# A change to a kernel

A Trainium2 kernel in raw Bass. Each change is traced through the code before it is run; then its result is given, and at the end why.

## The inputs

From the reference program:

~~~python
kernel_name = 'mk_cond_resid_d2_seqx_r4_2a4fdc'
~~~

The reference program's inputs, by name, type and shape:

~~~text
x: float32 [2, 1024, 256]
itok_B_0_2: int32 [2]
itok_B_0_15: int32 [2]
L0_cond_expert_wi: float32 [4, 256, 1024]
L0_cond_expert_wo: float32 [4, 1024, 256]
L0_cond_share_wi: float32 [3, 256, 1024]
L0_cond_share_wo: float32 [3, 1024, 256]
L0_cond_gate_vecs: float32 [3, 4]
L0_cond_gate_w1: float32 [1024, 256]
L0_cond_gate_w2: float32 [256, 4]
L1_cond_fc1_w: float32 [1024, 256]
L1_cond_fc1_b: float32 [1024]
L1_cond_fc2_w: float32 [192, 1024]
L1_cond_fc2_b: float32 [192]
L1_cond_experts_w: float32 [16, 64, 1024]
L1_cond_experts_b: float32 [16, 64]
~~~

## The kernel

This version passes the check below. Parts that the changes do not touch are left out, as marked.

~~~python
import concourse.bass as bass
from concourse import mybir
from contextlib import ExitStack
def residual_moe_program(nc, x, itok_gate, itok_part, expert_wi, expert_wo, share_wi, share_wo, gate_vecs,
                         gate_w1, gate_w2, fc1_w, fc1_b, fc2_w, fc2_b, experts_w, experts_b, out):
    f32 = mybir.dt.float32
    f32r = mybir.dt.float32r
    i32 = mybir.dt.int32
    ALU = mybir.AluOpType
    ACT = mybir.ActivationFunctionType
    AX = mybir.AxisListType
    P = 128
    B, S, D = x.shape
    F = share_wi.shape[2]
    SHARED = fc2_w.shape[0]
    NSH = share_wi.shape[0]
    NE = expert_wi.shape[0]
    NPART = experts_w.shape[0]
    T = 512
    TB = S // T
    DK = D // P
    NF = F // P
    J = NF // 2
    SHARPNESS = 10.0
    REST = SHARED - P
    Q = 32
# ... lines 27 to 31 left out
    NP = len(PASSES)
    NS = J * NP
    FIRST_PASS = [0, 2, 4, 5, 6, 8, 9, 10]
    NSETS = len(FIRST_PASS)
# ... lines 36 to 40 left out
    X_B11, X_B21, X_B22, X_T1, X_T2, X_T3, X_T4 = range(7)
    PRODUCTS = {"P1": (W_A11, X_B11, 0, True, False), "P2": (W_A12, X_B21, 0, False, True),
                "P6": (W_S2, X_T2, 1, True, True), "P7": (W_S3, X_T3, 1, True, False),
                "P4": (W_A22, X_T4, 1, False, True), "P5": (W_S1, X_T1, 2, True, False),
                "P3": (W_S4, X_B22, 2, False, True)}
    ORDER = ["P1", "P6", "P2", "P7", "P5", "P4", "P3"]
    BLOCK = {"11": (1, 0), "12": (1, 1), "21": (0, 0), "22": (0, 1)}
    USED = ["11", "21", "22", "12"]
# ... lines 49 to 57 stand in the diff
    POOL_LOW = L1_STEP + 1
    def made_of(s):
        return ["11", "22", "21", "12"] if s else USED
    def up_count(s, name):
        return 4 + len(ORDER) * (s - 1) + ORDER.index(name) + 1 if s else 1 + USED.index(name)
# ... lines 63 to 77 left out
    with ctx:
        def sb(name, shape, dt=f32):
            return ctx.enter_context(nc.sbuf_tensor(name, shape, dt))
        def sem(name):
            return ctx.enter_context(nc.semaphore(name))
        stage_up = sb("stage_up", [P, J, 8, P])
        stage_dn = sb("stage_dn", [P, NF, D])
        wu_hi = sb("wu_hi", [P, J, 7, P], f32r)
        wu_lo = sb("wu_lo", [P, J, 7, P], f32r)
        wd_hi = sb("wd_hi", [P, NF, D], f32r)
        wd_lo = sb("wd_lo", [P, NF, D], f32r)
# ... lines 89 to 94 stand in the diff
        u2 = sb("u2", [P, T])
        u3 = sb("u3", [P, T])
        c22 = sb("c22", [P, T])
        c21 = sb("c21", [P, T])
        c12 = sb("c12", [P, T])
        mix = sb("mix", [P, B * TB, DK, T])
        spill = sb("spill", [P, 2 * DK, T])
        back = sb("back", [P, 4, T])
        gw1 = sb("gw1", [P, (1 + NSH) * DK, D])
        gw2 = sb("gw2", [P, DK, 4])
        ident = sb("ident", [P, P])
        zeros = sb("zeros", [P, P])
# ... lines 107 to 126 left out
        held = nc.dram_tensor("held_share", [NSH, B, TB, P, DK * T], f32, kind="Internal").ap()
        held_x = nc.dram_tensor("held_x", [B, TB * DK, P, T], f32, kind="Internal").ap()
# ... lines 129 to 131 left out
        nat_x = mix[:, :, :, :].rearrange("p t k n -> p t (k n)").rearrange("p t (j d) -> p t j d", d=D)
# ... lines 133 to 142 left out
        T_HOME = [one, one, [x_raw[:, :]] + one[:3], two]
# ... lines 144 to 147 left out
        def x_of(q, op):
            b11, b21, _, b22 = x_home(q)
            t1, t2, t3, t4 = T_HOME[q]
# ... lines 151 to 155 left out
        up_ps = [bank(f"up_ps{i}") for i in range(3)]
        out_ps = [[bank(f"out_ps{t}{k}") for k in range(DK)] for t in range(TB)]
        aux_ps = bank("aux_ps")
        x_loaded = [sem(f"x_loaded{t}") for t in range(2 * TB)]
        x_blocks = [sem(f"x_blocks{t}") for t in range(TB)]
        up_loaded = [sem(f"up_loaded{j}") for j in range(J)]
        dn_loaded = [sem(f"dn_loaded{j}") for j in range(J)]
# ... lines 163 to 168 left out
        gw_loaded = sem("gw_loaded")
        bias_loaded = sem("bias_loaded")
# ... lines 171 to 177 stand in the diff
        x_turned = sem("x_turned")
        x_back = sem("x_back")
        raw_kept = sem("raw_kept")
        t_made = [sem(f"t_made{q}") for q in range(4)]
        xhi_done = [sem(f"xhi_done{q}") for q in range(4)]
        x_ready = [sem(f"x_ready{q}") for q in range(4)]
        x_ready_pool = [sem(f"x_ready_pool{q}") for q in range(4)]
        first_x_hi = sem("first_x_hi")
        first_x = sem("first_x")
        w_sums = sem("w_sums")
        first_hi = sem("first_hi")
# ... lines 189 to 195 left out
        up_done = sem("up_done")
# ... lines 197 to 222 left out
        UP_SPLIT = {J * (FIRST_PASS[m] - 1) + 1 + j: (m, j) for m in range(1, NSETS) for j in range(J)}
# ... lines 224 to 235 left out
        def _(sp):
            def load_pair(j, wi, wo):
                cols = slice(2 * j * P, (2 * j + 2) * P)
                for k in range(DK):
                    sp.dma_start(stage_up[:, j, 2 * k:2 * k + 2, :],
                                 wi[k * P:(k + 1) * P, cols].rearrange("p (f c) -> p f c", c=P))\
                        .then_inc(up_loaded[j], 16)
            def load_pair_down(j, wi, wo):
                cols = slice(2 * j * P, (2 * j + 2) * P)
                sp.dma_start(stage_dn[:, 2 * j:2 * j + 2, :], wo[cols, :].rearrange("(f p) d -> p f d", p=P))\
                    .then_inc(dn_loaded[j], 16)
            x_rows = x.rearrange("b (n p) d -> p (b n) d", p=P)
            for t in range(TB):
# ... lines 249 to 257 stand in the diff
                    for q in range(NQ):
                        dst = mix[q * Q:(q + 1) * Q, TB + t, k, :].rearrange("i (j c) -> i j c", c=Q)
                        sp.dma_start(dst, src[:, :, k, q, :]).then_inc(x_blocks[t], 16)
            for t in range(TB):
# ... lines 262 to 286 left out
            def source(m):
                p = FIRST_PASS[m]
                _, b, kind, i = PASSES[p]
                if kind == "share":
                    return share_wi[i], share_wo[i]
# ... lines 292 to 298 stand in the diff
                dn = back[:, 1, :].rearrange("p (f d c) -> p f d c", f=2, c=Q)
                rows = back[:, 1, :].rearrange("p (f d c) -> p f d c", f=NF, c=Q)
                wide = slice(2 * j * P, (2 * j + 2) * P)
                for q in range(NQ):
                    part = slice(q * Q, (q + 1) * Q)
                    if j == J:
                        src = experts_w[bass.ds(e_idx[1], 1), :, :]\
                            .rearrange("a (d i) (f q c) -> i (a d) f q c", i=Q, q=NQ, c=Q)
                        for d in range(DJ - SJ):
                            sp.dma_start(rows[part, :, d, :], src[:, d, :, q, :]).then_inc(raw_in[1], 16)
# ... lines 309 to 318 left out
            def keep_turned(j):
                sp.wait_ge(turned, 2 * j + (2 if j < J else 1))
                if j < J:
                    sp.dma_start(held_up[j], back[:, 2, :]).then_inc(turned_out[0], 16)
                    sp.dma_start(held_dn[j], back[:, 3, :]).then_inc(turned_out[1], 16)
                else:
                    sp.dma_start(held_rows, back[:, 3, :]).then_inc(turned_out[1], 16)
            def load_turned(j):
                sp.wait_ge(turned_out[0], 16 * J)
                for k in range(DK):
                    sp.dma_start(half(j, 0)[:, k * 2 * P:(k + 1) * 2 * P], held_up[j, :, k * 2 * P:(k + 1) * 2 * P])\
                        .then_inc(up_loaded[j], 16)
            def load_turned_down(j):
                sp.wait_ge(turned_out[1], 16 * (J + 1))
                sp.dma_start(stage_dn[:, 2 * j:2 * j + 2, :], held_dn[j].rearrange("p (f d) -> p f d", f=2))\
                    .then_inc(dn_loaded[j], 16)
            def load_rows():
# ... lines 336 to 348 stand in the diff
                if b == 0 and o == 0:
                    sp.wait_ge(held_out[0], 16 * 5)
                    sp.wait_ge(held_out[1], 16 * 5)
                    sp.wait_ge(x_out[1], 16)
# ... lines 353 to 363 left out
                elif o == 2:
                    sp.wait_ge(x_ready_pool[2], len(LOW_POOL[2]))
                    sp.wait_ge(x_ready[2], len(LOW_DVE[2]))
                else:
                    sp.wait_ge(wu_ready, set_count(L1_SET, 3))
                for i in [2, 3, 0, 1]:
                    src = held[i, b, t, :, k * T:(k + 1) * T] if i < NSH else held_x[b, block]
                    sp.dma_start(MIX_HOME[b][o][i], src).then_inc(held_in[4 * b + o], 16)
# ... lines 372 to 384 left out
            for it in range(NS):
                p, j = divmod(it, J)
# ... lines 387 to 392 stand in the diff
                    sp.wait_ge(wd_ready, dn_count(0, 0))
                    load_pair_down(0, *source(1))
                if it - 1 in UP_SPLIT and UP_SPLIT[it - 1][0] < L1_SET:
                    m, n = UP_SPLIT[it - 1]
# ... lines 397 to 401 left out
                if it - 1 in DN_SPLIT and DN_SPLIT[it - 1][0] < L1_SET:
                    m, n = DN_SPLIT[it - 1]
                    sp.wait_ge(wd_ready, dn_count(m, n))
                    if m + 1 < L1_SET:
# ... lines 406 to 413 stand in the diff
                    load_raw(RAW_AT.index(it))
                if it == 28:
# ... lines 416 to 440 left out
        def _(pool):
            def weight_sums(m, j):
                a21, a11, a22, a12, s1, s2, s3, s4 = (stage_up[:, j, i, :] for i in range(8))
                before = 4 * (set_count(m, j) - 1)
                pool.wait_ge(up_loaded[j], 32 * (m + 1))
                pool.tensor_tensor(s1, a21, a22, ALU.add).then_inc(w_sums, 1)
                pool.tensor_tensor(s3, a11, a21, ALU.subtract).then_inc(w_sums, 1)
                pool.wait_ge(w_sums, before + 1)
                pool.tensor_tensor(s2, s1, a11, ALU.subtract).then_inc(w_sums, 1)
                pool.wait_ge(w_sums, before + 3)
                pool.tensor_tensor(s4, a12, s2, ALU.subtract).then_inc(w_sums, 1)
            def up_low(m, j):
                pool.wait_ge(wu_hi_done, set_count(m, j))
                pool.tensor_tensor(wu_lo[:, j, :, :], stage_up[:, j, 1:8, :], wu_hi[:, j, :, :].bitcast(f32),
                                   ALU.subtract).then_inc(wu_ready, 1)
            def down_low(m, j):
                fs = slice(2 * j, 2 * j + 2)
                pool.wait_ge(wd_hi_done, dn_count(m, j))
                pool.tensor_tensor(wd_lo[:, fs, :], stage_dn[:, fs, :], wd_hi[:, fs, :].bitcast(f32),
                                   ALU.subtract).then_inc(wd_ready, 1)
            def rows_low(j):
                fs = slice(2 * j, 2 * j + 2)
                pool.wait_ge(rows_hi_done, j + 1)
                pool.tensor_tensor(wd_lo[:, fs, SHARED:D], rows_v[:, fs, :], wd_hi[:, fs, SHARED:D].bitcast(f32),
                                   ALU.subtract).then_inc(rows_ready, 1)
            def x_sum(q, op):
                b11, b21, b12, b22 = x_home(q)
                t1, t2, t3, t4 = T_HOME[q]
                if q == 1:
# ... lines 470 to 477 stand in the diff
                    pool.wait_ge(mix_step, max(mixed(q, 2), mixed(q, 3)))
                    if q == 2:
                        pool.wait_ge(mix_step, 4)
                if op in (X_T2, X_T4):
                    pool.wait_ge(t_made[q], 1 if op == X_T2 else 2)
                dst, a, b = {X_T1: (t1, b12, b11), X_T2: (t2, b22, t1), X_T3: (t3, b22, b12), X_T4: (t4, b21, t2)}[op]
                pool.tensor_tensor(dst, a, b, ALU.subtract).then_inc(t_made[q], 1)
            def x_low(q, op):
# ... lines 486 to 497 stand in the diff
                pool.tensor_tensor(third, third, whole, ALU.add).then_inc(part_done, 1)
            def last_low(s):
                n = ring(s, "12")
                pool.wait_ge(hi_done, made_count(s, "12"))
                pool.tensor_tensor(hid_lo[:, n, :], c12[:, :], hid_hi[:, n, :].bitcast(f32), ALU.subtract)\
                    .then_inc(hid_pool, 1)
            pool.memset(zeros[:, :], 0.0).then_inc(zeros_made, 1)
            pool.memset(ones[:, :], 1.0).then_inc(ident_made, 1)
            pool.memset(ident[:, :], 0.0).then_inc(ident_made, 1)
            pool.wait_ge(ident_made, 2)
# ... lines 508 to 515 stand in the diff
                if it >= POOL_LOW:
                    last_low(it)
                if it in UP_SPLIT:
                    if UP_SPLIT[it][0]:
                        weight_sums(*UP_SPLIT[it])
                    up_low(*UP_SPLIT[it])
                if it in DN_SPLIT:
                    down_low(*DN_SPLIT[it])
                if it in ROWS_SPLIT:
                    rows_low(ROWS_SPLIT[it])
                if it == 1:
                    for op in (X_T1, X_T2, X_T3, X_T4):
                        x_sum(1, op)
# ... lines 529 to 536 stand in the diff
                    x_low(2, X_B11)
                if it == 32:
                    x_low(2, X_B21)
                if it == 34:
                    x_sum(2, X_T1)
# ... lines 542 to 565 left out
        def _(pe):
            def product(ps, hi_w, lo_w, hi_m, lo_m, start, stop):
                pe.matmul(ps, hi_w, hi_m, start=start, stop=False, skip_group_check=True)
                pe.matmul(ps, hi_w, lo_m, start=False, stop=False, skip_group_check=True)
                return pe.matmul(ps, lo_w, hi_m, start=False, stop=stop, skip_group_check=True)
            def wait_x(q, op):
                if op in LOW_DVE[q]:
# ... lines 573 to 593 stand in the diff
                p, j = divmod(s, J)
                m, b, _, _ = PASSES[p]
                w, op, n, start, stop = PRODUCTS[name]
                if name == "P1":
                    if p == FIRST_PASS[m] or p == 1 and j == 0:
                        pe.wait_ge(wu_ready, set_count(m, j))
                    pe.wait_ge(hid_ready, low_count(s - 1, "11"))
                if name == "P6":
                    if s == 1:
                        pe.wait_ge(hid_ready, low_count(0, "21"))
                    else:
                        pe.wait_ge(sum_done, sum_count(s - 1, "21"))
                if name == "P5":
                    if s == 1:
                        pe.wait_ge(hid_ready, low_count(0, "22"))
                    else:
                        pe.wait_ge(sum_done, sum_count(s - 1, "12"))
                if name == "P2":
                    pe.wait_ge(p1_saved, s)
                if name == "P7":
                    pe.wait_ge(sum_done, sum_count(s, "U2"))
                if name == "P4":
                    pe.wait_ge(sum_done, sum_count(s, "U3"))
                if name == "P3":
                    pe.wait_ge(sum_done, sum_count(s, "22"))
                if s in X_STEP:
                    wait_x(X_STEP.index(s), op)
                product(up_ps[n][:, :], wu_hi[:, j, w, :], wu_lo[:, j, w, :], x_hi[:, b, op, :], x_lo[:, b, op, :],
                        start, stop).then_inc(up_done, 1)
            def down(s, blk, k):
                if s < 0:
                    return
                p, j = divmod(s, J)
                m = PASSES[p][0]
                c, t = BLOCK[blk]
                f = 2 * j + c
                if k == 0:
                    if blk == "11":
                        if p == FIRST_PASS[m]:
                            pe.wait_ge(wd_ready, dn_count(m, j))
                        if p == ROWS_PASS:
                            pe.wait_ge(rows_ready, j + 1)
                    if blk == "12" and s >= POOL_LOW:
                        pe.wait_ge(hid_pool, s - POOL_LOW + 1)
                    else:
# ... lines 639 to 646 stand in the diff
                stop = j == J - 1 and blk in ("21", "12")
                mm = product(out_ps[t][k][:, :], wd_hi[:, f, cols], wd_lo[:, f, cols], hid_hi[:, n, :],
# ... lines 649 to 654 stand in the diff
                up(it + 1, "P1")
                down(it, "21", 0)
                down(it, "21", 1)
                up(it + 1, "P6")
                down(it, "22", 0)
                up(it + 1, "P2")
                down(it, "22", 1)
                up(it + 1, "P7")
                up(it + 1, "P5")
                down(it, "12", 0)
# ... lines 665 to 677 stand in the diff
                if b or n:
                    pe.wait_ge(y_rows, 4 * b + n)
                else:
                    pe.wait_ge(gate_exp_done, B)
                for j in range(T // P):
                    cols = slice(j * P, (j + 1) * P)
                    mm = pe.transpose(aux_ps[:, cols], mix[:, TB * b + t, k, cols], ident[:, :])
                mm.then_inc(y_turned, 1)
            def gate_first(b):
# ... lines 687 to 689 left out
                for half in range(DK):
                    mm = pe.matmul(aux_ps[:, half * P:(half + 1) * P], gate_part[:, b, half * P:(half + 1) * P],
                                   ones[:, :], start=True, stop=True)
                mm.then_inc(gate_up, 1)
            def gate_second(b):
# ... lines 695 to 697 left out
                for half in range(DK):
                    mm = pe.matmul(aux_ps[:, 0:4], gate_hid[:, half, :], gw2[:, half, :],
                                   start=(half == 0), stop=(half == DK - 1))
                mm.then_inc(gate_logits, 1)
            def warm(n):
# ... lines 703 to 720 stand in the diff
                up(it + 1, "P1")
                if it == 40:
                    gate_second(1)
                down(it, "11", 0)
# ... lines 725 to 752 left out
                down(it, "12", 1)
            for n in range(1, 4):
                turn_y(1, n)
# ... lines 756 to 767 stand in the diff
                    act.wait_ge(sum_done, sum_count(s - 1, "U2"))
                if s > L1_STEP:
                    act.wait_ge(hid_ready, low_count(s - 1, "11"))
                act.copy(p1_copy[:, :], up_ps[0][:, :]).then_inc(p1_saved, 1)
            def high(s, blk):
                c, _ = BLOCK[blk]
                f = 2 * (s % J) + c
                if s == 0:
                    act.wait_ge(up_done, up_count(0, blk))
                    src = [up_ps[0], up_ps[1], up_ps[2], aux_ps][USED.index(blk)][:, :]
                elif blk == "11":
                    act.wait_ge(up_done, up_count(s, "P2"))
                    src = up_ps[0][:, :]
                else:
                    act.wait_ge(sum_done, sum_count(s, blk))
                    src = {"22": c22, "21": c21, "12": c12}[blk][:, :]
                if s >= L1_STEP:
                    g = s - L1_STEP
                    if blk == "11":
                        act.wait_ge(sum_done, sum_count(s, "U2"))
                        dst = p1_copy[:, :]
                    else:
                        dst = src
                    if g == 0 and blk == "11":
                        act.wait_ge(bias_loaded, 16 * (1 + 3 * B))
                    act.activation(dst, src, ACT.Gelu, bias=b1[:, f:f + 1]).then_inc(gelu_done, 1)
                    act.wait_ge(gelu_done, 4 * g + made_of(s).index(blk) + 1)
                    src = dst
                n = made_count(s, blk) - 1 - RING
                if n >= 0:
                    act.wait_ge(down_done, used_count(n // 4, made_of(n // 4)[n % 4]))
                dst = hid_hi[:, ring(s, blk), :]
                if s < L1_STEP:
                    act.activation(dst, src, ACT.Relu).then_inc(hi_done, 1)
                else:
                    act.copy(dst, src).then_inc(hi_done, 1)
# ... lines 804 to 810 left out
            def down_high(m, j):
                fs = slice(2 * j, 2 * j + 2)
                act.wait_ge(dn_loaded[j], 16 * (m + 1))
                if m:
                    act.wait_ge(down_done, used_count(J * (FIRST_PASS[m] - 1) + j, "12"))
                act.copy(wd_hi[:, fs, :], stage_dn[:, fs, :]).then_inc(wd_hi_done, 1)
# ... lines 817 to 822 left out
            def x_highs(q, *ops):
                for op in ops:
                    if op in (X_T1, X_T2, X_T3, X_T4):
                        act.wait_ge(t_made[q], 1 + [X_T1, X_T2, X_T3, X_T4].index(op))
                    elif q == 1:
                        act.wait_ge(x_back, 4)
                        act.wait_ge(up_done, 4)
                    else:
                        act.wait_ge(mix_step, mixed(q, {X_B11: 0, X_B21: 1, X_B22: 3}[op]))
                    act.copy(x_hi[:, X_BATCH[q], op, :], x_of(q, op)).then_inc(xhi_done[q], 1)
# ... lines 833 to 837 left out
            def take_out(p, t):
# ... lines 839 to 841 left out
                if kind == "share":
                    if p:
                        act.wait_ge(held_out[t], 16 * (2 * i + b))
                    else:
                        act.wait_ge(x_ready[1], len(LOW_DVE[1]))
                        act.wait_ge(x_ready_pool[1], len(LOW_POOL[1]))
                        act.wait_ge(x_out[1], 16)
# ... lines 849 to 851 left out
                    for k in range(DK):
                        op = act.copy(spill[:, DK * t + k, :], out_ps[t][k][:, :])
# ... lines 854 to 859 stand in the diff
                op.then_inc(out_taken[t], 1)
            def y_copy(b, n):
                t, k = divmod(n, DK)
                if b == 0 and n == 0:
                    act.wait_ge(wu_ready, set_count(L1_SET, J - 1))
                    act.wait_ge(x_ready[3], len(LOW_DVE[3]))
                    act.wait_ge(x_ready_pool[3], len(LOW_POOL[3]))
                    act.wait_ge(mix_step, 4 * B)
                act.wait_ge(y_turned, 4 * b + n + 1)
                act.copy(nat_y[:, TB * b + t, :, k * P:(k + 1) * P],
                         aux_ps[:, :].rearrange("p (j c) -> p j c", c=P)).then_inc(y_rows, 1)
# ... lines 871 to 874 left out
            def gate_relu(b):
                act.wait_ge(gate_up, b + 1)
                act.activation(gate_hid[:, :, :].rearrange("p k n -> p (k n)"), aux_ps[:, 0:DK * P], ACT.Relu)\
                    .then_inc(gate_hid_done, 1)
            def first_high(n):
                t, k = divmod(n, DK)
# ... lines 881 to 902 stand in the diff
                if s < NS:
                    save_p1(s)
# ... lines 905 to 944 left out
                if s < NS:
                    high(s, "22")
                if it in (45, 46):
                    y_copy(0, 2 * (it - 45))
                if s < NS:
                    high(s, "21")
                if it == 1:
                    x_highs(1, X_B11, X_B21, X_B22)
                if it == 2:
                    x_highs(1, X_T3, X_T4)
                if it == 28:
                    exp_of_logits(0)
                if it == 30:
                    x_highs(2, X_B11)
                if it == 32:
                    x_highs(2, X_B21)
# ... lines 961 to 977 left out
        def _(dve):
            def total(s, name):
                if name == "U2":
# ... lines 981 to 984 left out
                    out_, ps, other = u2, up_ps[1], p1_copy
                elif name == "U3":
                    dve.wait_ge(up_done, up_count(s, "P7"))
                    dve.wait_ge(sum_done, sum_count(s, "U2"))
                    out_, ps, other = u3, up_ps[1], u2
                elif name == "22":
                    dve.wait_ge(up_done, up_count(s, "P5"))
                    dve.wait_ge(sum_done, sum_count(s, "U3"))
                    out_, ps, other = c22, up_ps[2], u3
                elif name == "21":
                    dve.wait_ge(up_done, up_count(s, "P4"))
                    out_, ps, other = c21, up_ps[1], u2
                else:
# ... lines 998 to 1000 left out
                    out_, ps, other = c12, up_ps[2], u2
                dve.tensor_tensor(out_[:, :], ps[:, :], other[:, :], ALU.add).then_inc(sum_done, 1)
            def low(s, blk):
                dve.wait_ge(hi_done, made_count(s, blk))
                n = ring(s, blk)
                hi = hid_hi[:, n, :].bitcast(f32)
                if s < L1_STEP:
                    src = {"11": up_ps[0], "22": c22, "21": c21, "12": c12}[blk]
                    if s == 0:
                        src = [up_ps[0], up_ps[1], up_ps[2], aux_ps][USED.index(blk)]
                    dve.scalar_tensor_tensor(out=hid_lo[:, n, :], in0=src[:, :], scalar=0.0, in1=hi, op0=ALU.max,
                                             op1=ALU.subtract).then_inc(hid_ready, 1)
                else:
                    src = {"11": p1_copy, "22": c22, "21": c21, "12": c12}[blk]
                    dve.tensor_tensor(hid_lo[:, n, :], src[:, :], hi, ALU.subtract).then_inc(hid_ready, 1)
            def take_out(p, t):
# ... lines 1017 to 1021 left out
                for k in range(DK):
                    dst = mix[:, TB * b + t, k, :]
# ... lines 1024 to 1097 left out
            def mixture(b, o, *steps):
# ... lines 1099 to 1102 left out
                for step in steps:
# ... lines 1104 to 1108 left out
                    elif step == 1:
# ... lines 1110 to 1115 left out
                        dve.scalar_tensor_tensor(out=at, in0=at, scalar=gate[:, b, 0:1], in1=s2, op0=ALU.mult,
                                                 op1=ALU.add).then_inc(mix_part, 1)
                    elif step == 2:
                        dve.wait_ge(mix_part, 2 * n + 1 + b)
                        dve.scalar_tensor_tensor(out=at, in0=s0, scalar=gate[:, b, 1:2], in1=at, op0=ALU.mult,
                                                 op1=ALU.add).then_inc(mix_part, 1)
                    else:
                        dve.wait_ge(mix_part, 2 * n + 2 + b)
                        dve.scalar_tensor_tensor(out=at, in0=s1, scalar=gate[:, b, 2:3], in1=at, op0=ALU.mult,
                                                 op1=ALU.add).then_inc(mix_step, 1)
            def x_lows(q, *ops):
                for op in ops:
                    dve.wait_ge(xhi_done[q], X_MADE[q].index(op) + 1)
                    dve.tensor_tensor(x_lo[:, X_BATCH[q], op, :], x_of(q, op), x_hi[:, X_BATCH[q], op, :].bitcast(f32),
                                      ALU.subtract).then_inc(x_ready[q], 1)
            def first_low(n):
# ... lines 1132 to 1153 stand in the diff
                dve.transpose(spill[:, DK * t + k, :], mix[:, TB + t, k, :]).then_inc(x_back, 1)
            def turn(j):
                if j:
                    dve.wait_ge(turned_out[0], 16 * min(j, J))
                    dve.wait_ge(turned_out[1], 16 * j)
                if j < J:
                    dve.wait_ge(raw_in[0], 16 * NQ * DK * (j + 1))
                    dve.transpose(back[:, 2, :], back[:, 0, :]).then_inc(turned, 1)
                    dve.wait_ge(raw_in[1], 16 * NQ * 4 * (j + 1))
# ... lines 1163 to 1184 stand in the diff
                if j == 0 and p - 1 in (5, 10):
                    take_out(p - 1, 1)
# ... lines 1187 to 1206 left out
                if it == 41:
                    mixture(1, 1, 1, 2)
# ... lines 1209 to 1214 stand in the diff
                    if s >= L1_STEP:
                        low(s, "11")
                if it == 39:
                    token()
                    gate_terms(9)
                if s < NS:
# ... lines 1221 to 1224 left out
                    mixture(1, 1, 3)
                if it == 42:
                    mixture(1, 3, 2)
                if s < NS:
                    low(s, "22")
                if j == J - 1 and PASSES[p][2] in ("second", "last") and p != 10:
                    take_out(p, 0)
                if s < NS:
                    total(s, "12")
                if it == 28:
                    gate_maximum(0)
                if s < NS:
                    low(s, "21")
                if it == 28:
                    gate_softmax(0)
                if j == 0 and p - 1 in GATE_PASSES[0] + GATE_PASSES[1] and p - 1 not in (6, 9):
                    gate_terms(p - 1)
                if it == 0:
                    for t in range(TB):
# ... lines 1244 to 1252 stand in the diff
                    x_lows(2, X_T3, X_T4)
                if it == 40:
# ... lines 1255 to 1282 left out
~~~

## The check

Each version is built for the chip and then run in the instruction-level simulator with its race detector on. The run must end, and the outputs must be finite and agree with the reference within bounds. A version can fail by a data race, a semaphore race, a deadlock, NaN or inf, wrong values, a read of memory that it has not written, or a refusal by the build. The simulator fills memory that was never written with NaN and refuses most reads of bytes that still belong to an earlier tile.

## Change 1, to the kernel above

~~~diff
--- before.py
+++ after.py
@@ -49,9 +49,9 @@
     SUMS = ["U2", "U3", "22", "21", "12"]
     RING = 5
     X_BATCH = [0, 1, 0, 1]
-    X_MADE = [[X_T1, X_T2, X_T3, X_T4], [X_B11, X_B21, X_B22, X_T2, X_T1, X_T3, X_T4],
+    X_MADE = [[X_T2, X_T3, X_T1, X_T4], [X_B11, X_B21, X_B22, X_T2, X_T1, X_T3, X_T4],
               [X_B11, X_B21, X_T1, X_B22, X_T2, X_T3, X_T4], [X_B11, X_T1, X_B22, X_T2, X_T3, X_B21, X_T4]]
-    LOW_DVE = [[X_T1, X_T2, X_T3, X_T4], [X_B11, X_B21, X_B22, X_T2, X_T1], [X_T3, X_T4], [X_T2, X_T3, X_B21]]
+    LOW_DVE = [[X_T2, X_T3, X_T1, X_T4], [X_B11, X_B21, X_B22, X_T2, X_T1], [X_T3, X_T4], [X_T2, X_T3, X_B21]]
     LOW_POOL = [[], [X_T3, X_T4], [X_B11, X_B21, X_T1, X_B22, X_T2],
                 [X_B11, X_T1, X_B22, X_T4]]
     X_STEP = [1, J, L1_STEP, L1_STEP + J]
@@ -89,6 +89,7 @@
         x_hi = sb("x_hi", [P, B, 7, T], f32r)
         x_lo = sb("x_lo", [P, B, 7, T], f32r)
         x_raw = sb("x_raw", [P, T])
+        table = sb("table", [P, 1])
         hid_hi = sb("hid_hi", [P, RING, T], f32r)
         hid_lo = sb("hid_lo", [P, RING, T], f32r)
         p1_copy = sb("p1_copy", [P, T])
@@ -171,7 +172,6 @@
         out_stored = sem("out_stored")
         held_out = [sem(f"held_out{t}") for t in range(TB)]
         held_in = [sem(f"held_in{i}") for i in range(8)]
-        x_kept = sem("x_kept")
         x_out = [sem(f"x_out{b}") for b in range(B)]
         zeros_made = sem("zeros_made")
         ident_made = sem("ident_made")
@@ -249,9 +249,12 @@
                 for h in range(2):
                     sp.dma_start(nat_x[:, t, 2 * h:2 * h + 2, :], x_rows[:, 4 * t + 2 * h:4 * t + 2 * h + 2, :])\
                         .then_inc(x_loaded[2 * t + h], 16)
-            for j in range(1, J):
+            load_pair(1, share_wi[0], share_wo[0])
+            load_pair_down(0, share_wi[0], share_wo[0])
+            for j in range(2, J):
                 load_pair(j, share_wi[0], share_wo[0])
-                load_pair_down(j, share_wi[0], share_wo[0])
+                load_pair_down(j - 1, share_wi[0], share_wo[0])
+            load_pair_down(J - 1, share_wi[0], share_wo[0])
             def load_x(t):
                 src = x[1, t * T:(t + 1) * T, :].rearrange("(j i) (k q c) -> i j k q c", i=Q, k=DK, q=NQ)
                 for k in range(DK):
@@ -292,7 +295,7 @@
                 return expert(["first", "second"].index(kind), b)
             def load_raw(j):
                 if j == 0:
-                    sp.wait_ge(x_out[0], 16 * 4)
+                    sp.wait_ge(x_out[0], 16)
                 else:
                     sp.wait_ge(turned, 2 * j)
                 up = back[:, 0, :].rearrange("p (k n c) -> p k n c", k=DK, c=Q)
@@ -336,13 +339,9 @@
                 sp.wait_ge(wd_ready, dn_count(L1_SET, 0))
                 sp.dma_start(rows_v, held_rows.rearrange("p (f c) -> p f c", f=NF)).then_inc(rows_in, 16)
             def keep_x(b):
-                if b:
-                    sp.wait_ge(x_back, 4)
-                    sp.dma_start(held_x[1].rearrange("n p t -> p n t"), spill[:, :, :]).then_inc(x_out[1], 16)
-                else:
-                    sp.wait_ge(x_kept, 3)
-                    for i, src in enumerate([back[:, 0, :], back[:, 1, :], x_raw[:, :], back[:, 2, :]]):
-                        sp.dma_start(held_x[0, i], src).then_inc(x_out[0], 16)
+                sp.wait_ge(x_back if b else raw_kept, 4)
+                src = spill[:, :, :] if b else mix[:, 0:TB, :, :].rearrange("p t k n -> p (t k) n")
+                sp.dma_start(held_x[b].rearrange("n p t -> p n t"), src).then_inc(x_out[b], 16)
             def load_back(b, o):
                 block = MIX_ORDER[b][o]
                 t, k = divmod(block, DK)
@@ -387,6 +386,7 @@
                 if j == 0 and p and PASSES[p - 1][2] == "share":
                     hold(p - 1, 1)
                 if it == 1:
+                    keep_x(0)
                     keep_x(1)
                     sp.wait_ge(wu_ready, set_count(0, 1))
                     load_pair(1, *source(1))
@@ -406,8 +406,6 @@
                         load_pair_down(n, *source(m + 1))
                     else:
                         load_turned_down(n)
-                if it == 7:
-                    keep_x(0)
                 if it in KEEP_AT:
                     keep_turned(KEEP_AT.index(it))
                 if it in RAW_AT:
@@ -470,8 +468,6 @@
                     pool.wait_ge(x_back, 4)
                 elif op == X_T1:
                     pool.wait_ge(mix_step, max(mixed(q, 0), mixed(q, 2)))
-                    if q == 2:
-                        pool.wait_ge(x_out[0], 16 * 4)
                 elif op == X_T4:
                     pool.wait_ge(mix_step, mixed(q, 1))
                 else:
@@ -486,12 +482,6 @@
                 pool.wait_ge(xhi_done[q], X_MADE[q].index(op) + 1)
                 pool.tensor_tensor(x_lo[:, X_BATCH[q], op, :], x_of(q, op), x_hi[:, X_BATCH[q], op, :].bitcast(f32),
                                    ALU.subtract).then_inc(x_ready_pool[q], 1)
-            def x_as_whole():
-                pool.wait_ge(x_ready_pool[1], len(LOW_POOL[1]))
-                pool.wait_ge(x_ready[1], len(LOW_DVE[1]))
-                for n, op in enumerate([X_B11, X_B21, X_B22]):
-                    pool.tensor_tensor(back[:, n, :], x_hi[:, 0, op, :].bitcast(f32), x_lo[:, 0, op, :].bitcast(f32),
-                                       ALU.add).then_inc(x_kept, 1)
             def mixture(b, o):
                 _, _, third, whole = MIX_HOME[b][o]
                 pool.wait_ge(third_done, 4 * b + o + (0 if b else 1))
@@ -508,8 +498,8 @@
             pool.affine_select(out=ident[:, :], in_=ident[:, :], compare_op=ALU.not_equal, fill=1.0, base=0,
                                pattern=[[-1, P]], channel_multiplier=1).then_inc(ident_made, 1)
             weight_sums(0, 1)
+            down_low(0, 0)
             up_low(0, 1)
-            down_low(0, 0)
             for j in (2, 3, 0):
                 weight_sums(0, j)
             for it in range(NS):
@@ -529,8 +519,6 @@
                 if it == 2:
                     for op in LOW_POOL[1]:
                         x_low(1, op)
-                if it == 6:
-                    x_as_whole()
                 if it in MIX:
                     mixture(0, MIX[it])
                 if it == 30:
@@ -573,21 +561,31 @@
                     pe.wait_ge(x_ready[q], LOW_DVE[q].index(op) + 1)
                 elif op in LOW_POOL[q]:
                     pe.wait_ge(x_ready_pool[q], LOW_POOL[q].index(op) + 1)
-            def first(blk):
-                c, t = BLOCK[blk]
-                ps = [up_ps[0], up_ps[1], up_ps[2], aux_ps][USED.index(blk)]
+            def first(t):
+                blocks = USED[2 * t:2 * t + 2]
+                banks = [[up_ps[0], up_ps[1]], [up_ps[2], aux_ps]][t]
+                x_at = [[(0, X_B11), (0, X_B21)], [(1, 0), (0, X_B22)]][t]
                 for k in range(DK):
-                    w = 2 * k + c
-                    b, op = [[(0, X_B11), (0, X_B21)], [(1, 0), (0, X_B22)]][t][k]
-                    if blk == "11" and k == 0:
+                    b, op = x_at[k]
+                    pe.wait_ge(first_x_hi, 2 * t + k + 1)
+                    if (t, k) == (0, 0):
+                        pe.wait_ge(first_hi, 1)
+                    for blk, ps in zip(blocks, banks):
+                        pe.matmul(ps[:, :], wu_hi[:, J - 1, 2 * k + BLOCK[blk][0], :], x_hi[:, b, op, :],
+                                  start=k == 0, stop=False, skip_group_check=True)
+                    if (t, k) == (0, 0):
                         pe.wait_ge(first_w, 1)
-                    if blk == "11":
-                        pe.wait_ge(first_x, k + 1)
-                    if blk == "22":
-                        pe.wait_ge(first_x, 3 + k)
-                    mm = product(ps[:, :], wu_hi[:, J - 1, w, :], wu_lo[:, J - 1, w, :], x_hi[:, b, op, :],
-                                 x_lo[:, b, op, :], k == 0, k == DK - 1)
-                mm.then_inc(up_done, 1)
+                    for blk, ps in zip(blocks, banks):
+                        pe.matmul(ps[:, :], wu_lo[:, J - 1, 2 * k + BLOCK[blk][0], :], x_hi[:, b, op, :],
+                                  start=False, stop=False, skip_group_check=True)
+                for k in range(DK):
+                    b, op = x_at[k]
+                    pe.wait_ge(first_x, 2 * t + k + 1)
+                    for blk, ps in zip(blocks, banks):
+                        mm = pe.matmul(ps[:, :], wu_hi[:, J - 1, 2 * k + BLOCK[blk][0], :], x_lo[:, b, op, :],
+                                       start=False, stop=k == DK - 1, skip_group_check=True)
+                        if k == DK - 1:
+                            mm.then_inc(up_done, 1)
             def up(s, name):
                 if s >= NS:
                     return
@@ -639,8 +637,9 @@
                         pe.wait_ge(hid_ready, low_count(s, blk))
                     if j == 0 and p and blk in ("11", "22"):
                         pe.wait_ge(out_taken[t], evacuated(t, p - 1))
-                if s == 0:
-                    pe.wait_ge(t_made[0], 4 if (blk, k) == ("11", 1) else 3)
+                if s == 0 and blk in ("11", "22"):
+                    pe.wait_ge(raw_kept, {("11", 0): 1, ("11", 1): 2, ("22", 0): 3, ("22", 1): 4}[blk, k])
+                    pe.wait_ge(t_made[0], 1 if blk == "11" else 3)
                 cols = slice(k * P, (k + 1) * P)
                 n = ring(s, blk)
                 start = j == 0 and blk in ("11", "22")
@@ -649,6 +648,22 @@
                              hid_lo[:, n, :], start, stop)
                 if k == DK - 1:
                     mm.then_inc(down_done, 1)
+            def first_operands():
+                down(0, "11", 0)
+                down(0, "11", 1)
+                down(0, "21", 0)
+                down(0, "21", 1)
+                up(1, "P1")
+                up(1, "P6")
+                down(0, "22", 0)
+                up(1, "P2")
+                down(0, "22", 1)
+                up(1, "P7")
+                down(0, "12", 0)
+                up(1, "P5")
+                down(0, "12", 1)
+                up(1, "P4")
+                up(1, "P3")
             def last_operands(it):
                 down(it, "11", 0)
                 down(it, "11", 1)
@@ -665,13 +680,15 @@
                 up(it + 1, "P4")
                 down(it, "12", 1)
                 up(it + 1, "P3")
-            def turn_x(t, k):
-                for j in range(T // P):
-                    if k == 0 and j % 2 == 0:
-                        pe.wait_ge(x_loaded[2 * t + j // 2], 16)
-                    mm = pe.transpose(out_ps[t][k][:, j * P:(j + 1) * P], nat_x[:, t, j, k * P:(k + 1) * P],
-                                      ident[:, :])
-                mm.then_inc(x_turned, 1)
+            def turn_x(t):
+                for h in range(2):
+                    pe.wait_ge(x_loaded[2 * t + h], 16)
+                    for k in range(DK):
+                        for j in range(2 * h, 2 * h + 2):
+                            mm = pe.transpose(out_ps[t][k][:, j * P:(j + 1) * P],
+                                              nat_x[:, t, j, k * P:(k + 1) * P], ident[:, :])
+                        if h:
+                            mm.then_inc(x_turned, 1)
             def turn_y(b, n):
                 t, k = divmod(n, DK)
                 pe.wait_ge(out_taken[t], evacuated(t, L1_PASS + b))
@@ -703,18 +720,17 @@
                 for _ in range(n):
                     pe.matmul(up_ps[2][:, 0:P], zeros[:, :], zeros[:, :], start=True, stop=True)
             pe.wait_ge(zeros_made, 1)
-            warm(6)
+            warm(5)
             pe.wait_ge(ident_made, 3)
-            for k in range(DK):
-                turn_x(0, k)
-            for k in range(DK):
-                turn_x(1, k)
-            warm(2)
-            first("11")
-            first("21")
-            first("22")
-            first("12")
+            turn_x(0)
+            warm(1)
+            first(0)
+            turn_x(1)
+            first(1)
             for it in range(NS):
+                if it == 0:
+                    first_operands()
+                    continue
                 if it == X_STEP[3] - 1:
                     last_operands(it)
                     continue
@@ -756,12 +772,8 @@
         @block.scalar
         def _(act):
             def load_first():
-                for k in range(DK):
-                    act.dma_start(stage_up[:, 0, 2 * k:2 * k + 2, :],
-                                  share_wi[0][k * P:(k + 1) * P, 0:2 * P].rearrange("p (f c) -> p f c", c=P))\
-                        .then_inc(up_loaded[0], 16)
-                act.dma_start(stage_dn[:, 0:2, :], share_wo[0][0:2 * P, :].rearrange("(f p) d -> p f d", p=P))\
-                    .then_inc(dn_loaded[0], 16)
+                act.dma_start(stage_up[:, 0, 0:4, :].rearrange("p s c -> p (s c)").rearrange("p (k n) -> p k n", k=DK),
+                              share_wi[0][:, 0:2 * P].rearrange("(k p) n -> p k n", p=P)).then_inc(up_loaded[0], 32)
             def save_p1(s):
                 act.wait_ge(up_done, up_count(s, "P1"))
                 if s > 1:
@@ -854,6 +866,8 @@
                 else:
                     if t == 0:
                         act.wait_ge(pair_step, 5 * B)
+                    if b == 0:
+                        act.wait_ge(x_out[0], 16)
                     for k in range(DK):
                         op = act.activation(mix[:, TB * b + t, k, :], out_ps[t][k][:, :], ACT.Copy,
                                             scale=pair_w[:, b, 0:1])
@@ -881,22 +895,29 @@
                 act.wait_ge(x_turned, n + 1)
                 b, op = [(0, X_B11), (0, X_B21), (1, 0), (0, X_B22)][n]
                 act.copy(x_hi[:, b, op, :], out_ps[t][k][:, :]).then_inc(first_x_hi, 1)
+            def keep_raw(n):
+                t, k = divmod(n, DK)
+                act.wait_ge(x_turned, 2 * t + 2)
+                act.copy(mix[:, t, k, :], out_ps[t][k][:, :]).then_inc(raw_kept, 1)
+            act.wait_ge(zeros_made, 1)
+            act.copy(table[:, :], zeros[:, 0:1])
             load_first()
             first_high(0)
-            act.wait_ge(up_loaded[0], 32)
-            act.copy(wu_hi[:, J - 1, 0:4, :], stage_up[:, 0, 0:4, :]).then_inc(first_hi, 1)
             first_high(1)
-            act.wait_ge(x_turned, 3)
-            act.copy(x_raw[:, :], out_ps[1][0][:, :]).then_inc(raw_kept, 1)
+            keep_raw(0)
+            keep_raw(1)
             first_high(2)
             first_high(3)
+            keep_raw(2)
+            high(0, "11")
+            down_high(0, 0)
+            high(0, "21")
             up_high(0, 1)
-            down_high(0, 0)
-            high(0, "11")
-            x_highs(0, X_T1, X_T2)
-            high(0, "21")
-            x_highs(0, X_T3, X_T4)
+            keep_raw(3)
+            x_highs(0, X_T2)
+            x_highs(0, X_T3)
             high(0, "22")
+            x_highs(0, X_T1, X_T4)
             for it in range(NS):
                 p, j = divmod(it, J)
                 s = it + 1
@@ -1132,22 +1153,22 @@
                 t, k = divmod(n, DK)
                 b, op = [(0, X_B11), (0, X_B21), (1, 0), (0, X_B22)][n]
                 dve.wait_ge(first_x_hi, n + 1)
-                src = x_raw[:, :] if n == 2 else out_ps[t][k][:, :]
-                dve.tensor_tensor(x_lo[:, b, op, :], src, x_hi[:, b, op, :].bitcast(f32), ALU.subtract)\
+                dve.tensor_tensor(x_lo[:, b, op, :], out_ps[t][k][:, :], x_hi[:, b, op, :].bitcast(f32), ALU.subtract)\
                     .then_inc(first_x, 1)
             def first_sum(op):
                 t1, t2, t3, t4 = T_HOME[0]
                 if op == X_T1:
-                    dve.wait_ge(raw_kept, 1)
-                    dve.tensor_tensor(t1, x_raw[:, :], out_ps[0][0][:, :], ALU.subtract).then_inc(t_made[0], 1)
+                    dve.wait_ge(raw_kept, 3)
+                    dst, a, b = t1, mix[:, 1, 0, :], out_ps[0][0][:, :]
                 elif op == X_T2:
                     dve.wait_ge(t_made[0], 1)
-                    dve.tensor_tensor(t2, out_ps[1][1][:, :], t1, ALU.subtract).then_inc(t_made[0], 1)
+                    dst, a, b = t2, out_ps[1][1][:, :], t1
                 elif op == X_T3:
-                    dve.tensor_tensor(t3, out_ps[1][1][:, :], x_raw[:, :], ALU.subtract).then_inc(t_made[0], 1)
+                    dst, a, b = t3, out_ps[1][1][:, :], mix[:, 1, 0, :]
                 else:
                     dve.wait_ge(t_made[0], 2)
-                    dve.tensor_tensor(t4, out_ps[0][1][:, :], t2, ALU.subtract).then_inc(t_made[0], 1)
+                    dst, a, b = t4, mix[:, 0, 1, :], t2
+                dve.tensor_tensor(dst, a, b, ALU.subtract).then_inc(t_made[0], 1)
             def x_back_turn(t, k):
                 if k == 0:
                     dve.wait_ge(x_blocks[t], 16 * DK * NQ)
@@ -1163,22 +1184,24 @@
                 else:
                     dve.wait_ge(raw_in[1], 16 * NQ * (4 * J + DJ - SJ))
                 dve.transpose(back[:, 3, :], back[:, 1, :]).then_inc(turned, 1)
-            first_low(0)
+            dve.wait_ge(up_loaded[0], 32)
+            dve.tensor_copy(wu_hi[:, J - 1, 0:4, :], stage_up[:, 0, 0:4, :]).then_inc(first_hi, 1)
             dve.wait_ge(first_hi, 1)
             dve.tensor_tensor(wu_lo[:, J - 1, 0:4, :], stage_up[:, 0, 0:4, :], wu_hi[:, J - 1, 0:4, :].bitcast(f32),
                               ALU.subtract).then_inc(first_w, 1)
+            first_low(0)
             first_low(1)
             first_low(2)
             first_low(3)
             first_sum(X_T1)
+            low(0, "11")
             first_sum(X_T2)
             first_sum(X_T3)
+            low(0, "21")
             first_sum(X_T4)
-            low(0, "11")
-            x_lows(0, X_T1, X_T2)
-            low(0, "21")
-            x_lows(0, X_T3, X_T4)
+            x_lows(0, X_T2)
             low(0, "22")
+            x_lows(0, X_T3, X_T1, X_T4)
             for it in range(NS):
                 p, j = divmod(it, J)
                 s = it + 1
@@ -1209,6 +1232,8 @@
                 if it == 42:
                     mixture(1, 2, 3)
                     mixture(1, 3, 1)
+                if it == 3:
+                    x_lows(1, X_T1)
                 if s < NS:
                     total(s, "U3")
                     total(s, "22")
@@ -1244,9 +1269,9 @@
                         for k in range(DK):
                             x_back_turn(t, k)
                 if it == 1:
-                    x_lows(1, X_B11, X_B21, X_B22)
+                    x_lows(1, X_B11, X_B21)
                 if it == 2:
-                    x_lows(1, X_T2, X_T1)
+                    x_lows(1, X_B22, X_T2)
                 if it in MIX:
                     mixture(0, MIX[it], 1, 2, 3)
                 if it == 38:
~~~

### Trace

1. The hunks in order.
- X_MADE[0] and LOW_DVE[0] become [T2, T3, T1, T4].
- New SBUF `table` [P, 1]; `x_kept` removed.
- SP start: the down loads trail the up loads by one, and pair 0's down load moves to SP.
- `load_raw(0)` waits `x_out[0]` for 16 instead of 64. `keep_x(0)` sends `mix[:, 0:TB]` in one DMA after `raw_kept` 4, at it 1.
- Pool: the `x_out[0]` wait before q = 2's T1 and `x_as_whole` go; `down_low(0, 0)` moves ahead of `up_low(0, 1)`.
- PE: `first(t)`, the waits in `down` for s = 0, `first_operands`, `turn_x(t)`, warm counts.
- ACT: `load_first` is one DMA with increment 32, `table` copy, `keep_raw`, an `x_out[0]` wait in `take_out`, new prologue order.
- DVE: `first_low`, `first_sum`, the first `wu_hi` copy, new prologue order; batch 1's B22 low moves to it 2 and its T1 low to it 3.

2. First load. `stage_up[:, 0, 0:4, :]` viewed as [P, 2, 256] takes k at slots 2k and 2k+1, the same slots as the two old DMAs. Its increment is 32, and DVE waits 32. The Trainium skill's DMA page allows a completion increment that is a larger multiple of 16, the excess added by the sequencer, so the full value still needs all engines. The later wait `32 * (m + 1)` for m = 1 gets 32 + 2·16 = 64. `dn_loaded[0]` receives one 16 from `load_pair_down(0)`, matching `16 * (m + 1)`. The SP order is up 1, down 0, then up j and down j-1, then down J-1: every j once.

3. `table`: 4 bytes, written from `zeros[:, 0:1]` after `zeros_made` 1 (the Pool memset). It is never read.

4. `nat_x[:, t]` is the same memory as `mix[:, t]` (1024 fp32). Does `keep_raw(0)` overwrite rows that PE still turns? `turn_x(0)` increments `x_turned` at h = 1, k = 0 and k = 1, giving 1 and 2. The wait is `2 * t + 2`: 2 for t = 0, 4 for t = 1, each after every transpose of that t. PE matmuls complete in order, so the slot is free. `first_high(0)` at `x_turned` 1 reads a complete bank 00, because all four column blocks of k = 0 precede that increment; PE is then in bank 01.

5. `first(0)`: banks up_ps[0] ("11", c = 1) and up_ps[1] ("21", c = 0). k = 0 hi starts both, then lo weights, then k = 1 hi and lo, then hi weights times x_lo for k = 0, 1. That makes three products per k and one start per bank. `first_hi` and `first_w` come from DVE before `first_low(0)`. `first_x` reaches 1, 2 before t = 0's last matmuls. `up_done` goes 1 for "11", 2 for "21", then 3 and 4 for "22", "12", equal to `1 + USED.index`. Interleaved groups lie in different banks, so no start clears another's bits. `warm` last wrote up_ps[2] before `first(1)` started it, on the same engine.
Does DVE's `first_low` need PE work that waits on it? `turn_x(1)` follows `first(0)`, which needs `first_x` 2; DVE supplies 2 from t = 0 alone. No cycle. ACT's `keep_raw(0)`, `keep_raw(1)` need only `x_turned` 2.

6. Reuse of the out banks. `down(0, "11", 0)` overwrites out_ps[0][0]; its readers are `first_high(0)`, `first_low(0)`, `keep_raw(0)` and T1. PE waited `first_x`, now waits `raw_kept` 1 and `t_made` 1. k = 1 overwrites out_ps[0][1]; T4 now reads `mix[:, 0, 1, :]`, so `raw_kept` 2 suffices. "22" overwrites out_ps[1][k]: `raw_kept` 3 and 4, `t_made` 3 after T2 and T3. "21" and "12" follow their starts in the same banks.

7. DVE's reads of mix: T1 waits `raw_kept` 3, covering mix[1][0]; T4 reads mix[0][1], kept at 2. Both written first.

8. T order. ACT makes T2, T3, T1, T4, waiting `t_made` 2, 3, 1, 4; DVE produces T1..T4 in turn. X_MADE[0] gives `xhi_done` 1, 2, 3, 4 in that order, and DVE lows T2 | T3, T1, T4 match LOW_DVE[0]. PE's P6 needs 1, P7 2, P5 3, P4 4.

9. Step 0 cycle test. ACT before the loop: `high(0, "11")`, `down_high(0, 0)`, `high(0, "21")`, `up_high(0, 1)`, `keep_raw(3)`. Pool: sums, `down_low` on `wd_hi_done`, `up_low`. The Pool order matches ACT's. PE's P1 waits for `wu_ready` and "11" low; P2 waits `p1_saved` 1, given by `save_p1(1)` at it 0 after P1. `down(0, "12", 0)` now precedes P5. Would DVE wait for P5 before lowering "12"? `total(1, "22")` is the P5 waiter. The call of `low(it, "12")` is not printed; if it stands ahead of the totals there is no cycle.

10. `keep_x(0)`: (t k) order 00, 01, 10, 11 is the old B11, B21, B12, B22 order and matches `divmod(block, DK)`. `raw_kept` reaches 4 in the ACT prologue. The first printed ACT write of mix for b = 0 after the `keep_raw` copies waits `x_out[0]` 16.

11. Removing `x_as_whole` removes waits on `x_ready[1]` 5 and `x_ready_pool[1]` 2, which also stood before `load_raw(0)` wrote `back`. If `one` lies in `back` (its definition is left out), are T reads of q = 1 still ordered? ACT `take_out(0, t)` waits both counts before it increments `out_taken`, and SP's `hold(0, 1)` at it 4 (body unseen) would follow it. Old `load_raw(0)` needed `keep_x(0)` at it 7, so RAW_AT[0] is no earlier than 7. The chain appears to hold.
`x_raw` is no longer written at the start; q = 2's T1 is now its first printed writer, so the dropped Pool wait protects nothing.

12. The T1 low at it 3. P5 of s = 4 needs `x_ready[1]` 5. DVE reaches it before `total(4, "U3")`, whose P7 needs no T1. `total(4, "U2")` needs P6 (T2, count 4, from it 2) and `save_p1(4)`, printed first in ACT's body. ACT `take_out(0, 0)` waits for this low, as before. It would deadlock only if it stood before an ACT high that DVE needs earlier in it 3; that call site is left out. P3's B22 is index 3, lowered at it 2.

13. PSUM overlap. `first_low(0)` on DVE and `keep_raw(0)` on ACT may read bank 00 together; T2 and T3 may meet `keep_raw(3)` at bank 11. The Trainium skill's PSUM page says that reads against reads in one bank and quadrant collide on the chip. The bytes are not modified, so values are not raced; whether the simulator's detector counts two reads is not stated by it. This stays the main open risk, with B as its letter.

14. The riskiest new access is `keep_raw` writing mix over nat_x, closed by `act.wait_ge(x_turned, 2 * t + 2)`, followed by the out-bank reuse closed by `raw_kept` and `t_made`. Every printed write-read pair is ordered and counts agree. The remaining doubts are simultaneous PSUM reads and unseen call sites at it 0 and 3. The forecast is a pass.

Verdict before the run: it passes the check (chance of passing: 69 in 100).

### Result

The version failed with a data race.

~~~text
PsumBankConflict: PSUM bank conflict (core 0): DVE READ(out_ps00) and the earlier Activation READ(out_ps00) both use PSUM bank 3, partitions 0-31, and nothing orders them: the earlier instruction is Activation instruction #5 and engine DVE is only synchronized with Activation instructions through #3.
Prior Instruction I-4216 : ACT TensorCopy wait:S[x_turned]>=2 out=[dt.float32@mix_set:[[4096, 128], [1, 512]]] in=[dt.float32@out_ps00_set:[[512, 128], [1, 512]]]  update:S[raw_kept]++1
Current Instruction I-5401 : DVE TensorTensor wait:S[first_x_hi]>=1 out=[dt.float32r@x_lo_set:[[7168, 128], [1, 512]]] in=[dt.float32@out_ps00_set:[[512, 128], [1, 512]], dt.float32@x_hi_set:[[7168, 128], [1, 512]]] op=AluOpType.subtract  update:S[first_x]++1
~~~

## Trying a fix

Step 13 found it: the message's I-4216 is `keep_raw(0)`, waiting `x_turned` 2, and I-5401 is `first_low(0)`, waiting `first_x_hi` 1, both on `out_ps00`. Keeps 1 to 3 slip alike. Waiting `first_x`, and `t_made[0]` 3 for the last keep, orders every pair.

~~~diff
--- before.py
+++ after.py
@@ -899,4 +899,8 @@
                 t, k = divmod(n, DK)
                 act.wait_ge(x_turned, 2 * t + 2)
+                if n < 3:
+                    act.wait_ge(first_x, n + 1)
+                else:
+                    act.wait_ge(t_made[0], 3)
                 act.copy(mix[:, t, k, :], out_ps[t][k][:, :]).then_inc(raw_kept, 1)
             act.wait_ge(zeros_made, 1)
~~~

Each keep now follows DVE's low read of its bank, and `keep_raw(3)` also follows T2 and T3; T1 already waits `raw_kept` 3. DVE reaches `t_made[0]` 3 with `raw_kept` 3 and `hi_done` 1, both given before ACT stops there, so no cycle shows. The risk left is a fault hidden behind this one, chiefly the unseen place of the `"12"` low against P5, or the dropped `x_as_whole` waits. Chance of passing: 78 in 100.

The patched version passed the check.

The run confirms that the added waits remove the reported conflict and that no second fault shows in the simulator. A pass settles nothing about the chip. The patch cures the fault: keeps 0 to 2 follow the low read of their bank, and `keep_raw(3)` follows T2 and T3. The change's copies stay, though `keep_raw(0)` and `keep_raw(1)` now hold `first_high(2)` behind DVE. The `"12"` low and `x_as_whole` doubts rested on left-out lines.

## Why change 1 failed

The deciding rule is on the Trainium skill's PSUM page, and the message enforces it: two engines may not use one bank and quadrant at once, reads against reads included. Before the change ACT's extra copy read `out_ps[1][0]` alone, and DVE took that block from `x_raw`. On a chip, reads that overlap in time raise error 1004 and mostly return wrong data; whether these overlap there was not run.

The trace in hindsight. Step 13 found the exact pair, `first_low(0)` with `keep_raw(0)` on bank 00, but then said "values are not raced" and treated the detector's view of two reads as open. The first claim is false: the PSUM page it cites says colliding readers mostly get wrong data. With no wait between the two printed calls, the page's rule already decided for a conflict, and step 14's "Every printed write-read pair is ordered" left read-read pairs out.

Step 13's second pair, T2 and T3 with `keep_raw(3)` on bank 11, was likewise unordered in the failing version; the patched version waits for `t_made[0]` 3.

Step 6's "PE waited `first_x`" holds for the waits in `first`, which PE passes before `down(0, "11", 0)`. The line that the change removed from `down` waited `t_made[0]` for 3, or 4 for "11" with k = 1.

Step 12's "index 3" for B22 is wrong as an index: `LOW_DVE[1].index(X_B22)` is 2, and 3 is the count that PE waits for.

To carry over. When a change adds a ScalarE read of a PSUM bank that VectorE also reads, look for a semaphore wait that orders the two reads, just as for a write. Data that stays unmodified is no protection, since the chip's collision rule counts reads against reads.
